# A change to a kernel

A Trainium2 kernel in Tile for eight cores. Each change is traced through the code before it is run; then its result is given, and at the end why.

## The inputs

From the reference program:

~~~python
kernel_name = 'mk_metaformer_d1_conv_nchw768_r4_69ce9d'
~~~

The reference program's inputs, by name, type and shape, before any split over the cores:

~~~text
x: bfloat16 [8, 192, 16, 16]
L0_conv_Wq: bfloat16 [192, 192]
L0_conv_Wk: bfloat16 [192, 192]
L0_conv_Wv: bfloat16 [192, 192]
L0_conv_Wb: bfloat16 [192, 12]
L0_conv_Wo: bfloat16 [192, 192]
L0_ffn_router_w: bfloat16 [192, 8]
L0_ffn_w_gate: bfloat16 [8, 192, 192]
L0_ffn_w_up: bfloat16 [8, 192, 192]
L0_ffn_w_down: bfloat16 [8, 192, 192]
L0_ffn_ws_gate: bfloat16 [192, 768]
L0_ffn_ws_up: bfloat16 [192, 768]
L0_ffn_ws_down: bfloat16 [768, 192]
L0_ffn_sg_w: bfloat16 [192, 1]
L0_ffn_sg_b: bfloat16 [1]
~~~

## The kernel

This version passes the check below.

~~~python
import numpy as np
import ml_dtypes
import concourse.tile as tile
from concourse import mybir, bass
A = mybir.AluOpType
AF = mybir.ActivationFunctionType
BF = mybir.dt.bfloat16
F32 = mybir.dt.float32
I32T = mybir.dt.int32
def input_shard_spec():
    return {"x": (("core_a", "core_b", "hbm"), None, None, None)}
def _constants():
    bf = ml_dtypes.bfloat16
    c = np.zeros((128, 816), np.float32)
    p = np.arange(128)
    c[:, 0:128] = np.eye(128)
    c[:, 128:256] = (p[:, None] // 16) == (p[None] // 16)
    q, j = np.meshgrid(p % 32, np.arange(32), indexing="ij")
    same = (q // 16) == (j // 16)
    quad = (q // 4) == (j // 4)
    c[:, 256:288] = -1.0 * (quad & (q < j))
    c[:, 288:320] = -1.0 * (same & ~quad & (q > j))
    c[:, 320:352] = same & (q <= j)
    c[:, 352:384] = (q == j)
    c[:, 384:400] = (p[:, None] % 16) == np.arange(16)[None]
    c[:, 400] = (p % 32) < 16
    c[:, 401] = (p % 32) >= 16
    for g in range(2):
        for r in range(96):
            c[r, 416 + g * 192 + 2 * r + g] = 1.0
    return c.astype(bf)
def kernel(tc, ins, outs):
    nc = tc.nc
    V, S, G, T = nc.vector, nc.scalar, nc.gpsimd, nc.tensor
    out = outs[0]
    const_d = nc.inline_tensor(_constants(), name="ktab")
    from contextlib import ExitStack
    with tc.sbuf_pool(name="w", bufs=1) as wp, tc.sbuf_pool(name="a", bufs=1) as sb, \
            tc.psum_pool(name="ps", bufs=4) as pp, ExitStack() as late:
        pools = {}
        def bank(dt=F32, n=512, tag="b"):
            pool, bufs = {"b": (pp, 2), "f": (pp, 2), "o": (pools.get("c"), 2), "m": (pools.get("c"), 1), "s": (pools.get("c"), 1)}[tag]
            return pool.tile([128, n], dt, name="bk", tag=tag, bufs=bufs)
        def rsqrt(v, shape, name):
            y = sb.tile(shape, F32, name=name + "_y")
            a = sb.tile(shape, F32, name=name + "_a")
            q = sb.tile(shape, F32, name=name + "_q")
            V.tensor_scalar(y[:].bitcast(I32T), v.bitcast(I32T), -0.5, float(0x5F3759DF), A.mult, A.add)
            if shape[1:] == [1]:
                V.scalar_tensor_tensor(a[:], y[:], v, y[:], A.mult, A.mult)
            else:
                V.tensor_tensor(a[:], y[:], y[:], A.mult)
                V.tensor_tensor(a[:], a[:], v, A.mult)
            V.tensor_scalar(q[:], a[:], 0.375, -1.25, A.mult, A.add)
            V.tensor_tensor(q[:], q[:], a[:], A.mult)
            V.scalar_tensor_tensor(y[:], q[:], 1.875, y[:], A.add, A.mult)
            return y
        x = wp.tile([96, 2, 256], BF, name="x")
        nc.sync.dma_start(out=x[:], in_=ins["x"][0:1].rearrange("o (p g) a b -> p (o g) (a b)", g=2))
        onesC = wp.tile([128, 128], BF, name="onesC")
        V.memset(onesC[:], 1.0 / 256.0)
        wc = wp.tile([96, 2, 588], BF, name="wc")
        def chan(ap):
            return ap.rearrange("(p g) d -> p g d", g=2)
        nc.sync.dma_start(out=wc[:, :, 192:384], in_=chan(ins["L0_conv_Wk"][:, :]))
        nc.sync.dma_start(out=wc[:, :, 0:192], in_=chan(ins["L0_conv_Wq"][:, :]))
        dm = wp.tile([128, 2], F32, name="dm")
        V.memset(dm[:], 0.0)
        S.activation(dm[:], dm[:], AF.Silu)
        kt = wp.tile([128, 816], BF, name="kt")
        nc.gpsimd.dma_start(out=kt[:], in_=const_d[:, :])
        nc.sync.dma_start(out=wc[:, :, 384:576], in_=chan(ins["L0_conv_Wv"][:, :]))
        nc.sync.dma_start(out=wc[:, :, 576:588], in_=chan(ins["L0_conv_Wb"][:, :]))
        wo = wp.tile([128, 2, 192], BF, name="wo")
        nc.sync.dma_start(out=wo[:, 0, :], in_=ins["L0_conv_Wo"][0:128, :])
        nc.sync.dma_start(out=wo[0:64, 1, :], in_=ins["L0_conv_Wo"][128:192, :])
        rw = wp.tile([96, 2, 9], BF, name="rw")
        nc.sync.dma_start(out=rw[:, :, 0:8], in_=chan(ins["L0_ffn_router_w"][:, :]))
        nc.sync.dma_start(out=rw[:, :, 8:9], in_=chan(ins["L0_ffn_sg_w"][:, :]))
        sgb = wp.tile([128, 1], BF, name="sgb")
        nc.sync.dma_start(out=sgb[:], in_=ins["L0_ffn_sg_b"][:].unsqueeze(0).broadcast_to([128, 1]))
        wsg = wp.tile([96, 2, 768], BF, name="wsg")
        nc.sync.dma_start(out=wsg[:], in_=chan(ins["L0_ffn_ws_gate"][:, :]))
        wsu = wp.tile([96, 2, 768], BF, name="wsu")
        nc.sync.dma_start(out=wsu[:], in_=chan(ins["L0_ffn_ws_up"][:, :]))
        wsd = wp.tile([128, 6, 192], BF, name="wsd")
        nc.sync.dma_start(out=wsd[:], in_=ins["L0_ffn_ws_down"][:, :].rearrange("(p i) d -> p i d", i=6))
        wg = wp.tile([96, 2, 8, 192], BF, name="wg")
        wu = wp.tile([96, 2, 8, 192], BF, name="wu")
        for e in range(8):
            nc.sync.dma_start(out=wg[:, :, e, :], in_=ins["L0_ffn_w_gate"][e:e + 1].rearrange("o (p g) d -> p (o g) d", g=2))
            nc.sync.dma_start(out=wu[:, :, e, :], in_=ins["L0_ffn_w_up"][e:e + 1].rearrange("o (p g) d -> p (o g) d", g=2))
        wd = wp.tile([128, 12, 192], BF, name="wd")
        nc.sync.dma_start(out=wd[:], in_=ins["L0_ffn_w_down"][:, :, :].rearrange("e h d -> (e h) d").rearrange("(p i) d -> p i d", i=12))
        ident = kt[:, 0:128]
        bd16 = kt[:, 128:256]
        mNT = kt[:, 256:288]
        mOff = kt[:, 288:320]
        mP = kt[:, 320:352]
        i16 = kt[:, 384:400]
        def isel(g):
            return kt[0:96, 416 + 192 * g:608 + 192 * g]
        NdX = sb.tile([128, 24, 128], BF, name="NdX")
        MtX = sb.tile([128, 24, 128], BF, name="MtX")
        KP = sb.tile([128, 24, 256], BF, name="KP")
        WU = sb.tile([128, 24, 2, 32], BF, name="WU")
        zz = wp.tile([128, 512], BF, name="zz")
        kn = sb.tile([128, 2, 256], BF, name="kn")
        bk = sb.tile([128, 2, 256], BF, name="bk")
        qn = sb.tile([128, 2, 256], BF, name="qn")
        V.memset(NdX[:], 0.0)
        for t_ in (kn, bk, qn):
            G.memset(t_[:, :, 192:256], 0.0)
        G.memset(zz[:], 0.0)
        G.memset(KP[:, :, 128:256], 0.0)
        G.memset(MtX[:], 0.0)
        G.memset(WU[:], 0.0)
        meo = wp.tile([128, 2], F32, name="meo")
        sbh = sb.tile([128, 1], F32, name="sbh")
        G.tensor_copy(meo[:], kt[:, 400:402])
        G.tensor_scalar(sbh[:], sgb[:], 0.5, None, A.mult)
        pm = bank()
        for g in range(2):
            T.matmul(pm[0:96, 0:256], onesC[0:96, 0:96], x[:, g, :], start=(g == 0), stop=(g == 1))
        xc = sb.tile([96, 2, 256], BF, name="xc")
        sq = sb.tile([96, 2, 256], BF, name="sq")
        pv = bank(tag="f")
        var = sb.tile([128, 2], F32, name="var")
        rh = sb.tile([128, 2], F32, name="rh")
        for hf in range(2):
            t = slice(128 * hf, 128 * hf + 128)
            V.scalar_tensor_tensor(xc[:, :, t], pm[0:96, t].unsqueeze(1).broadcast_to([96, 2, 128]), -256.0 / 192.0, x[:, :, t], A.mult, A.add)
            S.activation(sq[:, :, t], xc[:, :, t], AF.Square)
        for hf in range(2):
            for g in range(2):
                T.matmul(pv[:, hf:hf + 1], sq[:, g, 128 * hf:128 * hf + 128], onesC[0:96, 0:1], start=(g == 0), stop=(g == 1))
        rs_ = []
        for hf in range(2):
            one = slice(hf, hf + 1)
            V.tensor_scalar(var[:, one], pv[:, one], 256.0 / 192.0, 1e-6, A.mult, A.add)
            rs_.append(rsqrt(var[:, one], [128, 1], f"ln1{hf}"))
            V.tensor_scalar(rh[:, one], rs_[hf][:], 0.5, None, A.mult)
        qk = sb.tile([128, 2, 384], BF, name="qk")
        vs = sb.tile([128, 2, 192], BF, name="vs")
        be = sb.tile([128, 2, 12], F32, name="be")
        tt = sb.tile([128, 2, 192], F32, name="tt")
        sqk = sb.tile([128, 2, 384], BF, name="sqk")
        ssq = sb.tile([128, 2, 24], F32, name="ssq")
        R = sb.tile([128, 24, 64], BF, name="R")
        kT = sb.tile([128, 2, 256], BF, name="kT")
        bT = sb.tile([128, 2, 256], BF, name="bT")
        qT = sb.tile([128, 2, 256], BF, name="qT")
        KE = sb.tile([128, 2, 2, 256], BF, name="KE")
        BQ = sb.tile([128, 2, 4, 256], BF, name="BQ")
        def hd(ap):
            return ap.rearrange("p (h d) -> p h d", d=16)
        def bc(ap, n):
            return ap.unsqueeze(2).broadcast_to([128, n, 16])
        b8 = bd16.rearrange("p (c d) -> p c d", c=8)
        def blow(eng, dst, src, n):
            eng.tensor_tensor(dst.rearrange("p u (c d) -> p u c d", c=8), src.unsqueeze(2).broadcast_to([128, n, 8, 16]),
                              b8.unsqueeze(1).broadcast_to([128, n, 8, 16]), A.mult)
        for hf in range(2):
            t = slice(128 * hf, 128 * hf + 128)
            p1, p2 = bank(), bank(tag="f")
            for g in range(2):
                T.matmul(p1[:, 0:384], xc[:, g, t], wc[:, g, 0:384], start=(g == 0), stop=(g == 1))
            for g in range(2):
                T.matmul(p2[:, 0:204], xc[:, g, t], wc[:, g, 384:588], start=(g == 0), stop=(g == 1))
            for g in range(2):
                T.matmul(p2[:, 204:396], xc[:, g, t], isel(g), start=(g == 0), stop=(g == 1))
            S.activation(qk[:, hf, :], p1[:, 0:384], AF.Silu, scale=rs_[hf][:, 0:1])
            S.activation(be[:, hf, :], p2[:, 192:204], AF.Tanh, scale=rh[:, hf:hf + 1])
            S.activation(vs[:, hf, :], p2[:, 0:192], AF.Silu, scale=rs_[hf][:, 0:1])
            S.activation(tt[:, hf, :], p2[:, 204:396], AF.Copy, scale=rs_[hf][:, 0:1])
        def norm(hf):
            V.tensor_tensor(sqk[:, hf, :], qk[:, hf, :], qk[:, hf, :], A.mult)
            V.tensor_reduce(ssq[:, hf, :], hd(sqk[:, hf, :]), mybir.AxisListType.X, A.add)
            V.tensor_scalar(ssq[:, hf, :], ssq[:, hf, :], 1e-6, None, A.add)
            V.tensor_scalar(be[:, hf, :], be[:, hf, :], 0.5, 0.5, A.mult, A.add)
            rn = rsqrt(ssq[:, hf, :], [128, 24], f"l2{hf}")
            u = slice(12 * hf, 12 * hf + 12)
            V.tensor_tensor(hd(kn[:, hf, 0:192]), hd(qk[:, hf, 192:384]), bc(rn[:, 12:24], 12), A.mult)
            V.tensor_tensor(hd(bk[:, hf, 0:192]), hd(kn[:, hf, 0:192]), bc(be[:, hf, :], 12), A.mult)
            V.tensor_tensor(hd(qn[:, hf, 0:192]), hd(qk[:, hf, 0:192]), bc(rn[:, 0:12], 12), A.mult)
            G.tensor_tensor(R[:, u, 48:64], hd(vs[:, hf, :]), bc(be[:, hf, :], 12), A.mult)
            G.tensor_copy(R[:, u, 32:48], hd(bk[:, hf, 0:192]))
            blow(G, KP[:, u, 0:128], hd(kn[:, hf, 0:192]), 12)
        Nc = sb.tile([128, 24, 32], BF, name="Nc")
        Pc = sb.tile([128, 24, 32], BF, name="Pc")
        Mc = sb.tile([128, 24, 32], BF, name="Mc")
        Mt = sb.tile([128, 24, 32], BF, name="Mt")
        Z = [sb.tile([128, 24, 64], BF, name=f"Z{i}") for i in range(3)]
        Y = [sb.tile([128, 24, 32], BF, name=f"Y{i}") for i in range(2)]
        def spread(dst, src, u, engs):
            for r in range(4):
                s = slice(32 * r, 32 * r + 32)
                e = engs[r]
                (e.copy if e is S else e.tensor_copy)(dst[s, u, 32 * r:32 * r + 32], src[s, u, :])
        def flip(src):
            z = bank(BF, 1024, tag="f")
            for ab in range(2):
                T.transpose(z[:, 128 * ab:128 * ab + 128], src[:, 128 * ab:128 * ab + 128], ident)
            return z[:, 0:256]
        def flips(hf):
            z = flip(kn[:, hf])
            S.copy(kT[:, hf], z)
            z2 = flip(bk[:, hf])
            V.tensor_copy(bT[:, hf], z2)
            for e in range(2):
                V.tensor_scalar(BQ[:, hf, e, :], bT[:, hf], meo[:, e:e + 1], None, A.mult)
                S.activation(KE[:, hf, e, :], z, AF.Copy, scale=meo[:, e:e + 1])
            z3 = flip(qn[:, hf])
            S.copy(qT[:, hf], z3)
            for e in range(2):
                V.tensor_scalar(BQ[:, hf, 2 + e, :], qT[:, hf], meo[:, e:e + 1], None, A.mult)
        def gram(hf, pool):
            q = pool.tile([128, 4, 512], F32, name="gq", tag="q")
            for w in range(2):
                lt, rt = (kT, BQ) if w == 0 else (bT, KE)
                n = 4 if w == 0 else 2
                for ab in range(2):
                    for r in range(4):
                        t = slice(128 * ab + 32 * r, 128 * ab + 32 * r + 32)
                        for p in range(4 - 2 * ab):
                            s = slice(32 * p, 32 * p + 32)
                            c0 = 192 * ab + 128 * w
                            T.matmul(q[32 * r:32 * r + 32, p, c0:c0 + 32 * n].rearrange("p (e t) -> p e t", e=n), lt[s, hf, t], rt[s, hf, :, t], start=True, stop=True)
            parts = [(0, 4, 0, 8), (1, 2, 8, 12)]
            def evac(dst, c0, m):
                for ab, np_, u0, u1 in parts:
                    V.tensor_tensor(dst[:, 12 * hf + u0:12 * hf + u1].rearrange("p (a h) w -> p a h w", h=2),
                                    q[:, 0:np_, 192 * ab + c0:192 * ab + c0 + 64].rearrange("p a (h w) -> p a h w", h=2),
                                    m.unsqueeze(1).unsqueeze(1).broadcast_to([128, np_, 2, 32]), A.mult)
            u = slice(12 * hf, 12 * hf + 12)
            evac(Nc, 0, mNT)
            spread(NdX, Nc, u, (V, S, V, S))
            evac(R[:, :, 0:32], 128, mOff)
            evac(Pc, 64, mP)
            spread(KP[:, :, 128:256], Pc, u, (G, G, G, G))
        def solve(hf):
            cur = R
            for it in range(3):
                for p in range(2):
                    u0 = 12 * hf + 6 * p
                    b = bank()
                    bv = b[:, 0:384].rearrange("p (u w) -> p u w", u=6)
                    T.matmul(bv, ident, R[:, u0:u0 + 6, :], start=True, stop=False, skip_group_check=True)
                    for u in range(6):
                        T.matmul(b[:, 64 * u:64 * u + 64], NdX[:, u0 + u, :], cur[:, u0 + u, :], start=False, stop=(u == 5), skip_group_check=True)
                    cp = V.tensor_copy if p else S.copy
                    if it < 2:
                        cp(Z[it][:, u0:u0 + 6, :], bv)
                    else:
                        cp(Mc[:, u0:u0 + 6, :], bv[:, :, 0:32])
                        cp(Z[2][:, u0:u0 + 6, 32:64], bv[:, :, 32:64])
                cur = Z[it]
            Yd = Z[2]
            u = slice(12 * hf, 12 * hf + 12)
            V.transpose(Mt[:, u, :].rearrange("p u w -> p (u w)"), Mc[:, u, :].rearrange("p u w -> p (u w)"))
            spread(MtX, Mt, u, (V, S, V, V))
            for it in range(3):
                for p in range(2):
                    u0 = 12 * hf + 6 * p
                    b = bank()
                    bv = b[:, 0:192].rearrange("p (u w) -> p u w", u=6)
                    T.matmul(bv, ident, Yd[:, u0:u0 + 6, 32:64], start=True, stop=False, skip_group_check=True)
                    for u in range(6):
                        rr = Yd[:, u0 + u, 32:64] if it == 0 else Y[it - 1][:, u0 + u, :]
                        T.matmul(b[:, 32 * u:32 * u + 32], MtX[:, u0 + u, :], rr, start=False, stop=(u == 5), skip_group_check=True)
                    cp = V.tensor_copy if p else S.copy
                    if it < 2:
                        cp(Y[it][:, u0:u0 + 6, :], bv)
                    else:
                        w4 = b[:, 0:192].rearrange("p (q h w d) -> p q h w d", q=3, h=2, w=2)
                        for h in range(2):
                            d = WU[:, u0:u0 + 6].rearrange("p (q h) w e -> p q h w e", h=2)[:, :, h, :, 16 * h:16 * h + 16]
                            cp(d, w4[:, :, h])
        Ac = sb.tile([128, 2, 8, 2, 16], BF, name="Ac")
        AX = sb.tile([128, 2, 8, 2, 128], BF, name="AX")
        Qw = sb.tile([128, 2, 2, 128], BF, name="Qw")
        Qt = sb.tile([128, 2, 2, 128], BF, name="Qt")
        BT = sb.tile([128, 2, 8, 2, 32], BF, name="BT")
        BB = sb.tile([128, 2, 8, 2, 32], BF, name="BB")
        def trans(hf):
            aq, bo = bank(tag="m"), bank(tag="o")
            for w, dst in ((1, bo), (0, aq)):
                T.matmul(dst[:], ident, zz[:], start=True, stop=False, skip_group_check=True)
                for ab in range(2):
                    for p in range(4 - 2 * ab):
                        for h in range(2):
                            u = 12 * hf + 8 * ab + 2 * p + h
                            T.matmul(dst[32 * p:32 * p + 32, 256 * ab:256 * ab + 256], WU[:, u, w, :], KP[:, u, :],
                                     start=False, stop=(h == 1), skip_group_check=True)
            def q8(b):
                return b[:].rearrange("p (a w c d) -> p c a w d", a=2, w=2, c=8)[:, :, :, 0, :]
            for h in range(2):
                S.activation(BT[:, hf, :, :, 16 * h:16 * h + 16], q8(bo), AF.Copy, scale=meo[:, h:h + 1])
            V.transpose(BB[:, hf].rearrange("p c a w -> p (c a w)"), BT[:, hf].rearrange("p c a w -> p (c a w)"))
            V.tensor_tensor(Ac[:, hf], i16.unsqueeze(1).unsqueeze(1).broadcast_to([128, 8, 2, 16]), q8(aq), A.subtract)
            for c0, c1 in ((0, 3), (3, 8)):
                blow(V, AX[:, hf, c0:c1].rearrange("p c a w -> p (c a) w"), Ac[:, hf, c0:c1].rearrange("p c a w -> p (c a) w"), 2 * (c1 - c0))
            S.mul(Qw[:, hf], aq[:].rearrange("p (a w t) -> p a w t", a=2, w=2)[:, :, 1, :], -1.0)
            G.tensor_tensor(Qt[:, hf], Qw[:, hf], qT[:, hf].rearrange("p (a t) -> p a t", a=2), A.add)
            return bo
        ST = [None, BB[:, 0, 0]]
        def outputs(c, bo):
            hf, k = c // 8, c % 8
            for ab in range(2):
                for p in range(4 - 2 * ab):
                    s = slice(32 * p, 32 * p + 32)
                    t = slice(16 * k, 16 * k + 16)
                    T.matmul(bo[s, 256 * ab + 128 + 16 * k:256 * ab + 144 + 16 * k], ST[c][s, ab, :], Qt[s, hf, ab, t], start=False, stop=True, skip_group_check=True)
        def step(c):
            hf, k = c // 8, c % 8
            b = bank(tag="s")
            for ab in range(2):
                T.matmul(b[:, 32 * ab:32 * ab + 32], AX[:, hf, k, ab, :], ST[c][:, ab, :], start=True, stop=True)
            nx = sb.tile([128, 2, 32], BF, name=f"S{c + 1}")
            V.tensor_tensor(nx[:], b[:, 0:64].rearrange("p (a w) -> p a w", a=2), BB[:, hf, k], A.add)
            ST.append(nx[:])
        oT = sb.tile([128, 2, 2, 128], BF, name="oT")
        x1 = sb.tile([128, 2, 192], F32, name="x1")
        x1b = sb.tile([128, 2, 192], BF, name="x1b")
        tn = sb.tile([128, 2, 192], BF, name="tn")
        st = sb.tile([128, 2, 6], F32, name="st")
        mv = sb.tile([128, 2, 2], F32, name="mv")
        v2 = sb.tile([128, 2], F32, name="v2")
        t2 = sb.tile([96, 2, 2, 128], BF, name="t2")
        m8 = sb.tile([128, 2, 8], F32, name="m8")
        ng = sb.tile([128, 2], F32, name="ng")
        th = sb.tile([128, 2, 8], F32, name="th")
        ta = sb.tile([128, 2], F32, name="ta")
        mk = sb.tile([128, 2, 8], F32, name="mk")
        ga = sb.tile([128, 2, 8, 16], BF, name="ga")
        al = sb.tile([128, 2], BF, name="al")
        gm = sb.tile([128, 2, 2, 128], BF, name="gm")
        def post(hf, bo):
            t = slice(128 * hf, 128 * hf + 128)
            one = slice(hf, hf + 1)
            S.copy(oT[:, hf], bo[:].rearrange("p (a w t) -> p a w t", a=2, w=2)[:, :, 1, :])
            b1 = bank(tag="f")
            y = b1[:, 0:192]
            for g in range(2):
                T.matmul(y, x[:, g, t], isel(g), start=(g == 0), stop=False)
            T.matmul(y, oT[:, hf, 0, :], wo[:, 0, :], start=False, stop=False)
            T.matmul(y, oT[0:64, hf, 1, :], wo[0:64, 1, :], start=False, stop=True)
            V.tensor_tensor(x1[:, hf, :], y, tt[:, hf, :], A.add)
            V.bn_stats(st[:, hf, :], x1[:, hf, :])
            V.bn_aggr(mv[:, hf, :], st[:, hf, :])
            V.tensor_scalar(v2[:, one], mv[:, hf, 1:2], 1e-5, None, A.add)
            r2 = rsqrt(v2[:, one], [128, 1], f"ln2{hf}")
            V.tensor_scalar(tn[:, hf, :], x1[:, hf, :], mv[:, hf, 0:1], r2[:, 0:1], A.subtract, A.mult)
            bt = bank(BF, 1024, tag="f")
            for g in range(2):
                T.transpose(bt[0:96, 128 * g:128 * g + 128], tn[:, hf, g::2], ident)
            V.tensor_copy(t2[:, hf], bt[0:96, 0:256].rearrange("p (g t) -> p g t", g=2))
            S.copy(x1b[:, hf, :], x1[:, hf, :])
            bl = bank(tag="f")
            for g in range(2):
                T.matmul(bl[:, 0:9], t2[:, hf, g, :], rw[:, g, :], start=(g == 0), stop=(g == 1))
            V.max(m8[:, hf, :], bl[:, 0:8])
            S.activation(ta[:, one], bl[:, 8:9], AF.Tanh, bias=sbh[:, 0:1], scale=0.5)
            V.tensor_scalar(ng[:, one], m8[:, hf, 0:1], m8[:, hf, 1:2], -0.5, A.add, A.mult)
            S.activation(th[:, hf, :], bl[:, 0:8], AF.Tanh, bias=ng[:, one])
            V.tensor_scalar(al[:, one], ta[:, one], 0.5, 0.5, A.mult, A.add)
            V.tensor_scalar(ta[:, one], ta[:, one], -0.25, 0.25, A.mult, A.add)
            V.tensor_scalar(mk[:, hf, :], bl[:, 0:8], m8[:, hf, 1:2], ta[:, one], A.is_ge, A.mult)
            V.scalar_tensor_tensor(ga[:, hf], th[:, hf, :].unsqueeze(2).broadcast_to([128, 8, 16]), 1.0,
                                   mk[:, hf, :].unsqueeze(2).broadcast_to([128, 8, 16]), A.add, A.mult)
            bg = bank(tag="f")
            T.matmul(bg[:, 0:128], ga[:, hf].rearrange("p e q -> p (e q)"), ident, start=True, stop=True)
            T.matmul(bg[:, 128:256], al[:, one].broadcast_to([128, 128]), ident, start=True, stop=True)
            V.tensor_copy(gm[:, hf], bg[:, 0:256].rearrange("p (a t) -> p a t", a=2))
        wgf = wg[:].rearrange("p g e h -> p g (e h)")
        wuf = wu[:].rearrange("p g e h -> p g (e h)")
        jobs = [("s", i) for i in range(0, 6, 2)] + [("r", i) for i in range(0, 12, 2)]
        fin = sb.tile([96, 2, 2, 128], BF, name="fin")
        every = sb.tile([96, 2, 8, 256], BF, name="every")
        def ffn(hf):
            po = bank(tag="o")
            T.matmul(po[0:96, 0:256], ident[:, 0:96], zz[:, 0:256], start=True, stop=False, skip_group_check=True)
            for g in range(2):
                T.matmul(po[0:96, 128 * g:128 * g + 128], x1b[:, hf, g::2], ident, start=False, stop=False, skip_group_check=True)
            hs = []
            def up(n):
                kind, i0 = jobs[n]
                b = bank(tag="bbm"[n % 3] if hf == 0 else "bfbfms"[n % 6])
                step_ = 6 if kind == "s" else 12
                for j, w_ in enumerate((wsg[:], wsu[:]) if kind == "s" else (wgf, wuf)):
                    for k in range(2):
                        for g in range(2):
                            T.matmul(b[:, 256 * j + 128 * k:256 * j + 128 * k + 128], w_[:, g, i0 + k::step_], t2[:, hf, g, :], start=(g == 0), stop=(g == 1))
                bv = b[:].rearrange("p (j a t) -> p j a t", j=2, a=2)
                s_ = sb.tile([128, 2, 128], BF, name=f"sg{hf}_{n}")
                h_ = sb.tile([128, 2, 128], BF, name=f"h{hf}_{n}")
                S.activation(s_[:], bv[:, 0], AF.Silu)
                V.tensor_tensor(s_[:], bv[:, 1], s_[:], A.mult)
                V.tensor_tensor(h_[:], s_[:], gm[:, hf, 1 if kind == "s" else 0, :].unsqueeze(1).broadcast_to([128, 2, 128]), A.mult)
                hs.append(h_)
            def down(n):
                kind, i0 = jobs[n]
                w_ = wsd if kind == "s" else wd
                for k in range(2):
                    for g in range(2):
                        T.matmul(po[0:96, 128 * g:128 * g + 128], w_[:, i0 + k, g::2], hs[n][:, k, :], start=False,
                                 stop=(n == len(jobs) - 1 and k == 1), skip_group_check=True)
            for n in range(len(jobs) + 2):
                if n < len(jobs):
                    up(n)
                if n >= 2:
                    down(n - 2)
            S.copy(fin[:, hf], po[0:96, 0:256].rearrange("p (g t) -> p g t", g=2))
            with tc.collective(replica_groups=[list(range(8))], shared_outs=[every[:, hf]], sems=1) as cc:
                (recv,) = cc.sems
                cc.remote_dma_broadcast_einops(every[:, hf], fin[:, hf].rearrange("p g t -> p (g t)"), remote_sem=recv, repeat="R p f -> S p R f")
                cc.wait_inc(recv, 16, acquire=[every[:, hf]])
            for g in range(2):
                (nc.sync, nc.scalar)[g].dma_start(out=out[:, :, :, :].rearrange("r (p g) a b -> p r g (a b)", g=2)[:, :, g, 128 * hf:128 * hf + 128],
                              in_=every[:, hf, :, 128 * g:128 * g + 128])
        with tc.psum_pool(name="pq", bufs=1) as pq:
            norm(0)
            flips(0)
            gram(0, pq)
            norm(1)
            flips(1)
            solve(0)
            gram(1, pq)
        pools["c"] = late.enter_context(tc.psum_pool(name="pc", bufs=1))
        bo0 = trans(0)
        for c in range(1, 8):
            step(c)
            outputs(c, bo0)
        solve(1)
        bo1 = trans(1)
        post(0, bo0)
        for c in range(8, 16):
            if c < 15:
                step(c)
            outputs(c, bo1)
        post(1, bo1)
        ffn(0)
        ffn(1)
~~~

## The check

Each version is built for the chip and then run in the instruction-level simulator with its race detector on. The run must end, and the outputs must be finite and agree with the reference within bounds. A version can fail by a data race, a semaphore race, a deadlock, NaN or inf, wrong values, a read of memory that it has not written, or a refusal by the build. The simulator fills memory that was never written with NaN and refuses most reads of bytes that still belong to an earlier tile. Tile gives a tile its slot at its first write; tiles of one tag take their slots in the order in which the code first writes them, while other ready work may be reordered; a deadlock over slots is found when the kernel is built.

## Change 1, to the kernel above

~~~diff
--- before.py
+++ after.py
@@ -38,6 +38,8 @@
     with tc.sbuf_pool(name="w", bufs=1) as wp, tc.sbuf_pool(name="a", bufs=1) as sb, \
             tc.psum_pool(name="ps", bufs=4) as pp, ExitStack() as late:
         pools = {}
+        early = ExitStack()
+        pq = early.enter_context(tc.psum_pool(name="pq", bufs=1))
         def bank(dt=F32, n=512, tag="b"):
             pool, bufs = {"b": (pp, 2), "f": (pp, 2), "o": (pools.get("c"), 2), "m": (pools.get("c"), 1), "s": (pools.get("c"), 1)}[tag]
             return pool.tile([128, n], dt, name="bk", tag=tag, bufs=bufs)
@@ -119,12 +121,18 @@
         sbh = sb.tile([128, 1], F32, name="sbh")
         G.tensor_copy(meo[:], kt[:, 400:402])
         G.tensor_scalar(sbh[:], sgb[:], 0.5, None, A.mult)
+        scr = pq.tile([128, 4, 512], F32, name="gq", tag="q")
+        def busy(rhs, count, n=256):
+            k = rhs.shape[0]
+            for i in range(count):
+                T.matmul(scr[:, i % 4, 0:n], onesC[0:k, :], rhs, start=True, stop=True)
+        busy(onesC[:], 18, 128)
         pm = bank()
         for g in range(2):
             T.matmul(pm[0:96, 0:256], onesC[0:96, 0:96], x[:, g, :], start=(g == 0), stop=(g == 1))
         xc = sb.tile([96, 2, 256], BF, name="xc")
         sq = sb.tile([96, 2, 256], BF, name="sq")
-        pv = bank(tag="f")
+        pv = [bank(), bank()]
         var = sb.tile([128, 2], F32, name="var")
         rh = sb.tile([128, 2], F32, name="rh")
         for hf in range(2):
@@ -133,11 +141,11 @@
             S.activation(sq[:, :, t], xc[:, :, t], AF.Square)
         for hf in range(2):
             for g in range(2):
-                T.matmul(pv[:, hf:hf + 1], sq[:, g, 128 * hf:128 * hf + 128], onesC[0:96, 0:1], start=(g == 0), stop=(g == 1))
+                T.matmul(pv[hf][:, 0:1], sq[:, g, 128 * hf:128 * hf + 128], onesC[0:96, 0:1], start=(g == 0), stop=(g == 1))
         rs_ = []
         for hf in range(2):
             one = slice(hf, hf + 1)
-            V.tensor_scalar(var[:, one], pv[:, one], 256.0 / 192.0, 1e-6, A.mult, A.add)
+            V.tensor_scalar(var[:, one], pv[hf][:, 0:1], 256.0 / 192.0, 1e-6, A.mult, A.add)
             rs_.append(rsqrt(var[:, one], [128, 1], f"ln1{hf}"))
             V.tensor_scalar(rh[:, one], rs_[hf][:], 0.5, None, A.mult)
         qk = sb.tile([128, 2, 384], BF, name="qk")
@@ -173,6 +181,11 @@
             S.activation(be[:, hf, :], p2[:, 192:204], AF.Tanh, scale=rh[:, hf:hf + 1])
             S.activation(vs[:, hf, :], p2[:, 0:192], AF.Silu, scale=rs_[hf][:, 0:1])
             S.activation(tt[:, hf, :], p2[:, 204:396], AF.Copy, scale=rs_[hf][:, 0:1])
+        busy(xc[:, 0, :], 6)
+        for hf in range(2):
+            busy(qk[:, hf, 0:256], 5)
+        busy(sqk[:, 0, 0:256], 5)
+        busy(sqk[:, 1, 0:256], 5)
         def norm(hf):
             V.tensor_tensor(sqk[:, hf, :], qk[:, hf, :], qk[:, hf, :], A.mult)
             V.tensor_reduce(ssq[:, hf, :], hd(sqk[:, hf, :]), mybir.AxisListType.X, A.add)
@@ -188,6 +201,7 @@
             blow(G, KP[:, u, 0:128], hd(kn[:, hf, 0:192]), 12)
         Nc = sb.tile([128, 24, 32], BF, name="Nc")
         Pc = sb.tile([128, 24, 32], BF, name="Pc")
+        Pr = sb.tile([128, 24, 32], BF, name="Pr")
         Mc = sb.tile([128, 24, 32], BF, name="Mc")
         Mt = sb.tile([128, 24, 32], BF, name="Mt")
         Z = [sb.tile([128, 24, 64], BF, name=f"Z{i}") for i in range(3)]
@@ -236,14 +250,18 @@
             evac(Nc, 0, mNT)
             spread(NdX, Nc, u, (V, S, V, S))
             evac(R[:, :, 0:32], 128, mOff)
-            evac(Pc, 64, mP)
+            for ab, np_, u0, u1 in parts:
+                S.copy(Pr[:, 12 * hf + u0:12 * hf + u1].rearrange("p (a h) w -> p a h w", h=2),
+                       q[:, 0:np_, 192 * ab + 64:192 * ab + 128].rearrange("p a (h w) -> p a h w", h=2))
+            G.tensor_tensor(Pc[:, u, :], Pr[:, u, :], mP.unsqueeze(1).broadcast_to([128, 12, 32]), A.mult)
             spread(KP[:, :, 128:256], Pc, u, (G, G, G, G))
         def solve(hf):
+            tg = "bf"[hf]
             cur = R
             for it in range(3):
                 for p in range(2):
                     u0 = 12 * hf + 6 * p
-                    b = bank()
+                    b = bank(tag=tg)
                     bv = b[:, 0:384].rearrange("p (u w) -> p u w", u=6)
                     T.matmul(bv, ident, R[:, u0:u0 + 6, :], start=True, stop=False, skip_group_check=True)
                     for u in range(6):
@@ -262,7 +280,7 @@
             for it in range(3):
                 for p in range(2):
                     u0 = 12 * hf + 6 * p
-                    b = bank()
+                    b = bank(tag=tg)
                     bv = b[:, 0:192].rearrange("p (u w) -> p u w", u=6)
                     T.matmul(bv, ident, Yd[:, u0:u0 + 6, 32:64], start=True, stop=False, skip_group_check=True)
                     for u in range(6):
@@ -298,8 +316,8 @@
                 S.activation(BT[:, hf, :, :, 16 * h:16 * h + 16], q8(bo), AF.Copy, scale=meo[:, h:h + 1])
             V.transpose(BB[:, hf].rearrange("p c a w -> p (c a w)"), BT[:, hf].rearrange("p c a w -> p (c a w)"))
             V.tensor_tensor(Ac[:, hf], i16.unsqueeze(1).unsqueeze(1).broadcast_to([128, 8, 2, 16]), q8(aq), A.subtract)
-            for c0, c1 in ((0, 3), (3, 8)):
-                blow(V, AX[:, hf, c0:c1].rearrange("p c a w -> p (c a) w"), Ac[:, hf, c0:c1].rearrange("p c a w -> p (c a) w"), 2 * (c1 - c0))
+            for e, c0, c1 in ((V, 0, 3), (G, 6, 8), (V, 3, 6)):
+                blow(e, AX[:, hf, c0:c1].rearrange("p c a w -> p (c a) w"), Ac[:, hf, c0:c1].rearrange("p c a w -> p (c a) w"), 2 * (c1 - c0))
             S.mul(Qw[:, hf], aq[:].rearrange("p (a w t) -> p a w t", a=2, w=2)[:, :, 1, :], -1.0)
             G.tensor_tensor(Qt[:, hf], Qw[:, hf], qT[:, hf].rearrange("p (a t) -> p a t", a=2), A.add)
             return bo
@@ -339,7 +357,7 @@
             t = slice(128 * hf, 128 * hf + 128)
             one = slice(hf, hf + 1)
             S.copy(oT[:, hf], bo[:].rearrange("p (a w t) -> p a w t", a=2, w=2)[:, :, 1, :])
-            b1 = bank(tag="f")
+            b1 = bank(tag="b")
             y = b1[:, 0:192]
             for g in range(2):
                 T.matmul(y, x[:, g, t], isel(g), start=(g == 0), stop=False)
@@ -351,12 +369,12 @@
             V.tensor_scalar(v2[:, one], mv[:, hf, 1:2], 1e-5, None, A.add)
             r2 = rsqrt(v2[:, one], [128, 1], f"ln2{hf}")
             V.tensor_scalar(tn[:, hf, :], x1[:, hf, :], mv[:, hf, 0:1], r2[:, 0:1], A.subtract, A.mult)
-            bt = bank(BF, 1024, tag="f")
+            bt = bank(BF, 1024, tag="b")
             for g in range(2):
                 T.transpose(bt[0:96, 128 * g:128 * g + 128], tn[:, hf, g::2], ident)
             V.tensor_copy(t2[:, hf], bt[0:96, 0:256].rearrange("p (g t) -> p g t", g=2))
             S.copy(x1b[:, hf, :], x1[:, hf, :])
-            bl = bank(tag="f")
+            bl = bank(tag="b")
             for g in range(2):
                 T.matmul(bl[:, 0:9], t2[:, hf, g, :], rw[:, g, :], start=(g == 0), stop=(g == 1))
             V.max(m8[:, hf, :], bl[:, 0:8])
@@ -368,7 +386,7 @@
             V.tensor_scalar(mk[:, hf, :], bl[:, 0:8], m8[:, hf, 1:2], ta[:, one], A.is_ge, A.mult)
             V.scalar_tensor_tensor(ga[:, hf], th[:, hf, :].unsqueeze(2).broadcast_to([128, 8, 16]), 1.0,
                                    mk[:, hf, :].unsqueeze(2).broadcast_to([128, 8, 16]), A.add, A.mult)
-            bg = bank(tag="f")
+            bg = bank(tag="b")
             T.matmul(bg[:, 0:128], ga[:, hf].rearrange("p e q -> p (e q)"), ident, start=True, stop=True)
             T.matmul(bg[:, 128:256], al[:, one].broadcast_to([128, 128]), ident, start=True, stop=True)
             V.tensor_copy(gm[:, hf], bg[:, 0:256].rearrange("p (a t) -> p a t", a=2))
@@ -376,7 +394,7 @@
         wuf = wu[:].rearrange("p g e h -> p g (e h)")
         jobs = [("s", i) for i in range(0, 6, 2)] + [("r", i) for i in range(0, 12, 2)]
         fin = sb.tile([96, 2, 2, 128], BF, name="fin")
-        every = sb.tile([96, 2, 8, 256], BF, name="every")
+        every = sb.tile([96, 2, 2, 8, 128], BF, name="every")
         def ffn(hf):
             po = bank(tag="o")
             T.matmul(po[0:96, 0:256], ident[:, 0:96], zz[:, 0:256], start=True, stop=False, skip_group_check=True)
@@ -385,7 +403,7 @@
             hs = []
             def up(n):
                 kind, i0 = jobs[n]
-                b = bank(tag="bbm"[n % 3] if hf == 0 else "bfbfms"[n % 6])
+                b = bank(tag="ffm"[n % 3] if hf == 0 else "fmbfsb"[n % 6])
                 step_ = 6 if kind == "s" else 12
                 for j, w_ in enumerate((wsg[:], wsu[:]) if kind == "s" else (wgf, wuf)):
                     for k in range(2):
@@ -396,7 +414,7 @@
                 h_ = sb.tile([128, 2, 128], BF, name=f"h{hf}_{n}")
                 S.activation(s_[:], bv[:, 0], AF.Silu)
                 V.tensor_tensor(s_[:], bv[:, 1], s_[:], A.mult)
-                V.tensor_tensor(h_[:], s_[:], gm[:, hf, 1 if kind == "s" else 0, :].unsqueeze(1).broadcast_to([128, 2, 128]), A.mult)
+                (V if hf else G).tensor_tensor(h_[:], s_[:], gm[:, hf, 1 if kind == "s" else 0, :].unsqueeze(1).broadcast_to([128, 2, 128]), A.mult)
                 hs.append(h_)
             def down(n):
                 kind, i0 = jobs[n]
@@ -410,28 +428,29 @@
                     up(n)
                 if n >= 2:
                     down(n - 2)
-            S.copy(fin[:, hf], po[0:96, 0:256].rearrange("p (g t) -> p g t", g=2))
-            with tc.collective(replica_groups=[list(range(8))], shared_outs=[every[:, hf]], sems=1) as cc:
-                (recv,) = cc.sems
-                cc.remote_dma_broadcast_einops(every[:, hf], fin[:, hf].rearrange("p g t -> p (g t)"), remote_sem=recv, repeat="R p f -> S p R f")
-                cc.wait_inc(recv, 16, acquire=[every[:, hf]])
-            for g in range(2):
+            for g in range(2):
+                (V.tensor_copy if g else S.copy)(fin[:, hf, g], po[0:96, 128 * g:128 * g + 128])
+            for g in range(2):
+                with tc.collective(replica_groups=[list(range(8))], shared_outs=[every[:, hf, g]], sems=1) as cc:
+                    (recv,) = cc.sems
+                    cc.remote_dma_broadcast_einops(every[:, hf, g], fin[:, hf, g], remote_sem=recv, repeat="R p f -> S p R f")
+                    cc.wait_inc(recv, 16, acquire=[every[:, hf, g]])
                 (nc.sync, nc.scalar)[g].dma_start(out=out[:, :, :, :].rearrange("r (p g) a b -> p r g (a b)", g=2)[:, :, g, 128 * hf:128 * hf + 128],
-                              in_=every[:, hf, :, 128 * g:128 * g + 128])
-        with tc.psum_pool(name="pq", bufs=1) as pq:
-            norm(0)
-            flips(0)
-            gram(0, pq)
-            norm(1)
-            flips(1)
-            solve(0)
-            gram(1, pq)
+                                                  in_=every[:, hf, g])
+        norm(0)
+        flips(0)
+        gram(0, pq)
+        norm(1)
+        flips(1)
+        solve(0)
+        gram(1, pq)
+        solve(1)
+        early.close()
         pools["c"] = late.enter_context(tc.psum_pool(name="pc", bufs=1))
         bo0 = trans(0)
         for c in range(1, 8):
             step(c)
             outputs(c, bo0)
-        solve(1)
         bo1 = trans(1)
         post(0, bo0)
         for c in range(8, 16):
~~~

### Trace

1. Hunks in order.
- `pq` is opened at the top through `early = ExitStack()`: 4 banks, tag "q", bufs=1.
- `scr` on tag "q", and `busy(rhs, count, n)`, which issues `T.matmul` from `onesC` and `rhs` into `scr`; first call on `onesC[:]`.
- `pv` becomes two tiles of tag "b" instead of one of tag "f".
- Five more `busy` calls after the projection loop: on `xc`, on `qk` twice, on `sqk` twice.
- New `Pr`; the mask for `Pc` moves from VectorE to a ScalarE copy plus a GpSimd multiply.
- `solve` takes tag `"bf"[hf]`; `solve(1)` moves before `early.close()`.
- The `blow` for `AX` is split in three, one part on GpSimd.
- `post` moves from tag "f" to "b"; `ffn` tags become "ffm" and "fmbfsb".
- `every` is reshaped to [96,2,2,8,128]; `fin` is copied per `g`; one collective per `g`.
- `h_` is computed on GpSimd for `hf` 0.

2. PSUM space. `pp` has two tags of 2 buffers: 4 banks. `scr` is [128, 4, 512] F32, 8 KiB per partition: 4 banks. The sum is 8, the whole PSUM. `pc` needs "o" 2 + "m" 1 + "s" 1 = 4, and is entered only after `early.close()`. The first use of a `pc` tag is in `trans(0)`, after that line. The total never exceeds 8.

3. Slot of `scr`. Its tag "q" has one buffer, and `gram` asks for `pool.tile([128, 4, 512], F32, name="gq", tag="q")` on it. Can `gram(0)` wait for ever? The accessors of `scr` are only the `busy` matmuls, all written before `gram(0)`, and none of them depends on `gram`. The release can therefore come, and `gram` follows it. No cycle here.

4. Operands of `busy`. Call 1: `rhs = onesC[:]`, k = 128, n = 128, output `scr[:, i % 4, 0:128]`, 18 trips: i = 0 bank 0, i = 9 bank 1, i = 17 bank 1. Writer: `V.memset(onesC[:], 1.0 / 256.0)`, printed well before. Each matmul has start and stop, so it overwrites, and nothing reads `scr`. Contraction partitions agree (128 and 128).
Call 2: `xc[:, 0, :]`, k = 96, n = 256. Writer: the `scalar_tensor_tensor` for hf 0 and 1, together columns 0:256, above the call.
Calls 3 and 4: `qk[:, hf, 0:256]`. Writer: `S.activation(qk[:, hf, :], p1[:, 0:384], AF.Silu, ...)` in the loop just above, both halves. These are covered.

5. Calls 5 and 6: `busy(sqk[:, 0, 0:256], 5)` and `busy(sqk[:, 1, 0:256], 5)`. Who writes `sqk` before them? The tile is made by `sqk = sb.tile([128, 2, 384], BF, name="sqk")`; that call writes nothing. The list of zeroed tiles is `NdX`, `kn`, `bk`, `qn`, `zz`, `KP`, `MtX`, `WU`; `sqk` is not in it. The projection loop writes `qk`, `be`, `vs`, `tt`. The only writer is `V.tensor_tensor(sqk[:, hf, :], qk[:, hf, :], qk[:, hf, :], A.mult)`, inside `norm`.

6. Is `norm` already run at that point? `def norm(hf):` is printed directly after the two calls, and a definition issues nothing. The calls `norm(0)` and `norm(1)` stand at the end of the kernel, after `def ffn`. `busy` itself is no deferred body: its loop issues the matmuls when called. So in the order of the code the ten reads of `sqk` come first and the write later. Dependencies are taken from the access history in that order: the read has no earlier writer to wait for, and the later write in `norm` becomes a write after a read, ordered behind the matmuls. No reordering can put the write first. On every schedule the matmul streams 256 columns of `sqk` that hold nothing written. A slot is given at the first write, so at the time of the read this tile has not even received one from a write.

7. How does it show? The result would go only into `scr`, which no line reads, so no output would become wrong by it. What remains is the access itself: a read of memory that was never written, with the NaN fill behind it if the read is carried out. It is not a race, since the write is ordered after the read.

8. `pv` on tag "b": `pm` takes slot 0, `pv[0]` slot 1, `pv[1]` slot 0 after `pm` is released. The readers of `pm` are the two `xc` operations, which precede `sq`, which `pv` needs anyway. `p1` for hf 0 then waits for `pv[0]`, read by `var`. It moves forward.

9. `Pc`. `Pr` halves: for ab 0, u 0:8 from `q[:, 0:4, 64:128]`; for ab 1, u 8:12 from `q[:, 0:2, 256:320]`. Twelve of twelve units are written before `G.tensor_tensor(Pc[:, u, :], Pr[:, u, :], ...)`. GpSimd cannot touch PSUM, as the Trainium skill's PSUM page says; here it reads `Pr` and `mP`, both SBUF.

10. The `blow` on GpSimd takes c 6:8, n = 4, with `AX`, `Ac` and `bd16` in SBUF; 0:3, 3:6 and 6:8 cover eight. `h_` on GpSimd reads `s_` and `gm`, SBUF tiles. Legal placements.

11. Tags later on. `solve(1)` now uses "f" only, and all its tiles end in copies. `post` takes four "b" tiles in turn: the third, `bl`, needs `b1`'s slot, whose reader is the `x1` add, already upstream of it; `bg` needs that of `bt`, read by the `t2` copy. In `ffn(0)` the sequence f, f, m repeats, and each `up` tile is read by its own `s_` operations. `po` for hf 0 needs the slot of `bo0`, read by `post(0)` before. No cycle appears.

12. Collective. `every[:, hf, g]` is [96, 8, 128], source `fin[:, hf, g]` [96, 128]; the pattern gives p, R, f. The output slice is also p 96, r 8, 128 columns. The wait with `acquire` stands before each `dma_start`. How the builder lowers two collectives in a row is not printed; the shapes fit.

13. Weighing. The one fault found is the read of `sqk` by the two last `busy` calls, ahead of its only writer in `norm`; it is certain on every schedule and comes early in the kernel. The other hunks close. A NaN seen in `scr` is the nearest other reading, but the unwritten read precedes it. The forecast is a failure by a read of memory that was never written.

Verdict before the run: it reads memory that it has not written, or goes out of bounds (chance of passing: 3 in 100).

### Result

The version read memory that it had not written, or went out of bounds.

~~~text
concourse.bass_interp.WorkerFailure: Worker process crashed during simulation: 1 (exit code 1), 2 (exit code 1), 3 (exit code 1), 4 (exit code 1), 5 (exit code 1), 6 (exit code 1), 7 (exit code 1), 8 (exit code 1)
Worker 1 raised RuntimeError: Attempt to read data for sbuf tensor sqk_234 (id: 44) accessed memory that's uninitialized
(The other workers' errors are in this exception's `raised`, and on stderr.)
~~~

## Trying a fix

Trace step 5 found it, with step 6: the message's `sqk_234` is the tile `sqk`, read by the added `busy(sqk[:, 0, 0:256], 5)` on worker 1 before its only writer, in `norm`. The same slip stands in the call on `sqk[:, 1, 0:256]`, so both squares must come first.

~~~diff
--- before.py
+++ after.py
@@ -185,8 +185,8 @@
         for hf in range(2):
             busy(qk[:, hf, 0:256], 5)
-        busy(sqk[:, 0, 0:256], 5)
-        busy(sqk[:, 1, 0:256], 5)
+        for hf in range(2):
+            V.tensor_tensor(sqk[:, hf, :], qk[:, hf, :], qk[:, hf, :], A.mult)
+            busy(sqk[:, hf, 0:256], 5)
         def norm(hf):
-            V.tensor_tensor(sqk[:, hf, :], qk[:, hf, :], qk[:, hf, :], A.mult)
             V.tensor_reduce(ssq[:, hf, :], hd(sqk[:, hf, :]), mybir.AxisListType.X, A.add)
             V.tensor_scalar(ssq[:, hf, :], ssq[:, hf, :], 1e-6, None, A.add)
~~~

Each square is now written from a finished `qk` half before its five matmuls, and `norm` still reads the same `sqk` values. All uses of `scr` stay ahead of `gram(0, pq)`, so the single slot of tag "q" frees; PSUM stays at eight banks. The crash came early, so the split collectives and most of the new tags have not yet been run; their shapes close on paper, which leaves a modest risk. Chance of passing: 88 in 100.

The patched version passed the check.

The passing run confirms that both `sqk` squares now precede their matmuls, and that the new tags and the split collectives, run together, pass the check. The patched version was not run on a chip. The patch cures the fault and keeps all ten matmuls. It takes both squares out of `norm` and places each ahead of its `busy` call, and so ahead of `norm(0)`, in the code. The projection loop, after the `qk` activation, would do as well.

## Why change 1 failed

The rule for these plain matmuls comes from the check: they may not read memory that was never written. Tile takes dependencies in traced order, so a later write is held behind an earlier read. Before the change `sqk` was safe because its only reader, the `V.tensor_reduce`, followed the write inside `norm`.

On a chip (not run) the code shows no harm. The stale product lands only in `scr`, which nothing reads, and `gram` restarts its own regions with `start=True`, which overwrites as the Trainium skill's PSUM page describes.

The trace in hindsight. The forecast was right. Steps 5 and 6 decided it, by finding the sole writer of `sqk` inside `norm` and seeing that a definition issues nothing. The recounted ten reads (5 + 5) hold, as do the 8 PSUM banks and the `scr` bank indices.

Step 5 has one false list: "The list of zeroed tiles is `NdX`, `kn`, `bk`, `qn`, `zz`, `KP`, `MtX`, `WU`" leaves out `dm`, zeroed by `V.memset(dm[:], 0.0)`. `sqk` is absent from the true list too, so the finding stands.

The result settles the doubt of step 7: the read itself is refused. Step 12 left the lowering of the two collectives open; the patched version passed with them in place.

To carry over. When filler matmuls are added that read existing buffers, check that each buffer's writer has been issued by a call, not merely placed in a function body, before the filler's own call.
